# First full version of the fused patch-tokenizer, linear-attention and top-2 expert block, written with explicit semaphores and per-engine hardware loops

A Trainium2 kernel in raw Bass, reviewed for correctness before it was run.

## The reference

~~~python
import numpy as np
import jax
import jax.numpy as jnp
def _softmax(x, axis=-1):
    return jax.nn.softmax(x, axis=axis)
def _gelu(x):
    return jax.nn.gelu(x, approximate=True)
def _silu(x):
    return jax.nn.silu(x)
def _sigmoid(x):
    return jax.nn.sigmoid(x)
def _layernorm(x, axis=-1, eps=1e-05):
    m = jnp.mean(x, axis=axis, keepdims=True)
    v = jnp.var(x, axis=axis, keepdims=True)
    return (x - m) / jnp.sqrt(v + eps)
def _scatter_add(tgt, idx, src, axis=0):
    return tgt.at[idx].add(src)
def _segment_sum(src, seg, n):
    return jax.ops.segment_sum(src, seg, n)
kernel_name = 'mk_early_fusion_d1_tok_img512_r4_22b54b'
def setup_inputs(seed: int=0):
    np.random.seed(seed)
    _w = jnp.asarray
    def _rec_inputs():
        import jax
        import jax.numpy as jnp
        _rk = jax.random.key(seed)
        x = -0.000356955 + 1 * jax.random.normal(jax.random.fold_in(_rk, 1), (8, 3, 112, 112), jnp.float32)
        txt = -0.000284838 + 0.576988 * jax.random.normal(jax.random.fold_in(_rk, 2), (8, 128, 128), jnp.float32)
        return (x, txt)
    x, txt = _rec_inputs()
    def _L0_tok_setup():
        import jax, jax.numpy as jnp
        import numpy as np
        IMG = 112
        P = 16
        C = 3
        D = 128
        DC = 8
        DS = 4
        NH = IMG // P
        NPATCH = NH * NH
        PDIM = C * P * P
        BATCH = 32
        EPS = 1e-05
        key = jax.random.key(seed)
        ks = jax.random.split(key, 10)
        def lin(k, fan_in, shape):
            bound = 1.0 / np.sqrt(fan_in)
            return jax.random.uniform(k, shape, jnp.float32, -bound, bound)
        return {'images': jax.random.normal(ks[0], (BATCH, C, IMG, IMG), jnp.float32), 'W_patch': lin(ks[1], PDIM, (PDIM, D)), 'b_patch': jnp.zeros((D,), jnp.float32), 'pos_embed': jax.random.normal(ks[2], (1, NPATCH, D), jnp.float32) * 0.02, 'W_coord': lin(ks[3], D, (D, DC)), 'b_coord': jnp.zeros((DC,), jnp.float32), 'W_spinor': lin(ks[4], D, (D, DS)), 'b_spinor': jnp.zeros((DS,), jnp.float32), 'W_embed': lin(ks[5], DC, (DC, D)), 'b_embed': jnp.zeros((D,), jnp.float32), 'ln_gamma': jnp.ones((D,), jnp.float32), 'ln_beta': jnp.zeros((D,), jnp.float32), 'W_out': lin(ks[6], D, (D, D)), 'b_out': jnp.zeros((D,), jnp.float32)}
    _L0_tok_all = _L0_tok_setup()
    _L0_tok_in = {k: v for k, v in _L0_tok_all.items() if k in ('W_patch', 'b_patch', 'pos_embed', 'W_coord', 'b_coord', 'W_spinor', 'b_spinor', 'W_embed', 'b_embed', 'ln_gamma', 'ln_beta', 'W_out', 'b_out')}
    del _L0_tok_all
    def _L0_attn_setup():
        import jax, jax.numpy as jnp
        import numpy as np
        import math
        D_MODEL = 128
        NUM_HEADS = 8
        LN_EPS = 1e-05
        key = jax.random.key(seed)
        ks = jax.random.split(key, 8)
        B, L, D = (2, 512, D_MODEL)
        x = jax.random.normal(ks[0], (B, L, D), dtype=jnp.float32)
        s = 0.02
        return {'x': x, 'W_qkv': jax.random.normal(ks[1], (D, 3 * D), dtype=jnp.float32) * s, 'b_qkv': jnp.zeros((3 * D,), dtype=jnp.float32), 'W_out': jax.random.normal(ks[2], (D, D), dtype=jnp.float32) * s, 'b_out': jnp.zeros((D,), dtype=jnp.float32), 'decay_logits': jnp.zeros((NUM_HEADS,), dtype=jnp.float32), 'ln_g': jnp.ones((D,), dtype=jnp.float32), 'ln_b': jnp.zeros((D,), dtype=jnp.float32)}
    _L0_attn_all = _L0_attn_setup()
    _L0_attn_in = {k: v for k, v in _L0_attn_all.items() if k in ('W_qkv', 'b_qkv', 'W_out', 'b_out', 'decay_logits', 'ln_g', 'ln_b')}
    del _L0_attn_all
    def _L0_ffn_setup():
        import jax, jax.numpy as jnp
        import numpy as np
        B, S, D = (32, 128, 128)
        E, H, O, K = (8, 512, 128, 2)
        key = jax.random.key(seed)
        ks = jax.random.split(key, 5)
        sc = lambda k, shape, scale: jax.random.normal(k, shape, jnp.float32) * scale
        return {'x': sc(ks[0], (B, S, D), 1.0), 'attn_w': sc(ks[1], (D, 1), 0.05), 'attn_b': jnp.zeros((1,), jnp.float32), 'gate_w': sc(ks[2], (D, E), 0.05), 'gate_b': jnp.zeros((E,), jnp.float32), 'w1': sc(ks[3], (E, D, H), 0.02), 'b1': jnp.zeros((E, H), jnp.float32), 'w2': sc(ks[4], (E, H, O), 0.02), 'b2': jnp.zeros((E, O), jnp.float32)}
    _L0_ffn_all = _L0_ffn_setup()
    _L0_ffn_in = {k: v for k, v in _L0_ffn_all.items() if k in ('attn_w', 'attn_b', 'gate_w', 'gate_b', 'w1', 'b1', 'w2', 'b2')}
    del _L0_ffn_all
    return {'x': x, 'txt': txt, 'L0_tok_W_patch': _L0_tok_in['W_patch'], 'L0_tok_b_patch': _L0_tok_in['b_patch'], 'L0_tok_pos_embed': _L0_tok_in['pos_embed'], 'L0_tok_W_coord': _L0_tok_in['W_coord'], 'L0_tok_b_coord': _L0_tok_in['b_coord'], 'L0_tok_W_spinor': _L0_tok_in['W_spinor'], 'L0_tok_b_spinor': _L0_tok_in['b_spinor'], 'L0_tok_W_embed': _L0_tok_in['W_embed'], 'L0_tok_b_embed': _L0_tok_in['b_embed'], 'L0_tok_ln_gamma': _L0_tok_in['ln_gamma'], 'L0_tok_ln_beta': _L0_tok_in['ln_beta'], 'L0_tok_W_out': _L0_tok_in['W_out'], 'L0_tok_b_out': _L0_tok_in['b_out'], 'L0_attn_W_qkv': _L0_attn_in['W_qkv'], 'L0_attn_b_qkv': _L0_attn_in['b_qkv'], 'L0_attn_W_out': _L0_attn_in['W_out'], 'L0_attn_b_out': _L0_attn_in['b_out'], 'L0_attn_decay_logits': _L0_attn_in['decay_logits'], 'L0_attn_ln_g': _L0_attn_in['ln_g'], 'L0_attn_ln_b': _L0_attn_in['ln_b'], 'L0_ffn_attn_w': _L0_ffn_in['attn_w'], 'L0_ffn_attn_b': _L0_ffn_in['attn_b'], 'L0_ffn_gate_w': _L0_ffn_in['gate_w'], 'L0_ffn_gate_b': _L0_ffn_in['gate_b'], 'L0_ffn_w1': _L0_ffn_in['w1'], 'L0_ffn_b1': _L0_ffn_in['b1'], 'L0_ffn_w2': _L0_ffn_in['w2'], 'L0_ffn_b2': _L0_ffn_in['b2']}
def reference(x, txt, L0_tok_W_patch, L0_tok_b_patch, L0_tok_pos_embed, L0_tok_W_coord, L0_tok_b_coord, L0_tok_W_spinor, L0_tok_b_spinor, L0_tok_W_embed, L0_tok_b_embed, L0_tok_ln_gamma, L0_tok_ln_beta, L0_tok_W_out, L0_tok_b_out, L0_attn_W_qkv, L0_attn_b_qkv, L0_attn_W_out, L0_attn_b_out, L0_attn_decay_logits, L0_attn_ln_g, L0_attn_ln_b, L0_ffn_attn_w, L0_ffn_attn_b, L0_ffn_gate_w, L0_ffn_gate_b, L0_ffn_w1, L0_ffn_b1, L0_ffn_w2, L0_ffn_b2):
    import jax
    import jax.numpy as jnp
    def _L0_tok_ref(images, W_patch, b_patch, pos_embed, W_coord, b_coord, W_spinor, b_spinor, W_embed, b_embed, ln_gamma, ln_beta, W_out, b_out):
        import jax, jax.numpy as jnp
        import numpy as np
        IMG = 112
        P = 16
        C = 3
        D = 128
        DC = 8
        DS = 4
        NH = IMG // P
        NPATCH = NH * NH
        PDIM = C * P * P
        BATCH = 32
        EPS = 1e-05
        B = images.shape[0]
        patches = images.reshape(B, C, NH, P, NH, P)
        patches = patches.transpose(0, 2, 4, 1, 3, 5).reshape(B, NPATCH, PDIM)
        x = patches @ W_patch + b_patch + pos_embed
        coords = x @ W_coord + b_coord
        spinor = x @ W_spinor + b_spinor
        K0 = jnp.sum(spinor * spinor, axis=-1)
        x_manifold = coords @ W_embed + b_embed
        x_enh = x_manifold * K0[..., None] + x
        mu = jnp.mean(x_enh, axis=-1, keepdims=True)
        var = jnp.mean(jnp.square(x_enh - mu), axis=-1, keepdims=True)
        x_norm = (x_enh - mu) * jax.lax.rsqrt(var + EPS) * ln_gamma + ln_beta
        return x_norm @ W_out + b_out
    def _L0_attn_ref(x, W_qkv, b_qkv, W_out, b_out, decay_logits, ln_g, ln_b):
        import jax, jax.numpy as jnp
        import numpy as np
        import math
        D_MODEL = 128
        NUM_HEADS = 8
        LN_EPS = 1e-05
        B, L, D = x.shape
        H = NUM_HEADS
        E = D // H
        qkv = x @ W_qkv + b_qkv
        q, k, v = jnp.split(qkv, 3, axis=-1)
        q = q.reshape(B, L, H, E)
        k = k.reshape(B, L, H, E)
        v = v.reshape(B, L, H, E)
        q = (jax.nn.elu(q) + 1.0) / math.sqrt(E)
        k = jax.nn.elu(k) + 1.0
        lam = 0.99 + 0.01 * jax.nn.sigmoid(decay_logits)
        lam = lam.reshape(1, 1, H, 1)
        idx = jnp.arange(L, dtype=jnp.float32).reshape(1, L, 1, 1)
        decay_k = lam ** (-idx)
        decay_q = lam ** idx
        k_d = k * decay_k
        kv = jnp.einsum('blhe,blhf->blhef', k_d, v)
        mem = jnp.cumsum(kv, axis=1)
        k_sum = jnp.cumsum(k_d, axis=1)
        q_d = q * decay_q
        num = jnp.einsum('blhe,blhef->blhf', q_d, mem)
        den = jnp.einsum('blhe,blhe->blh', q_d, k_sum)[..., None] + 1e-06
        out = (num / den).reshape(B, L, D)
        out = out @ W_out + b_out
        mu = jnp.mean(out, axis=-1, keepdims=True)
        var = jnp.var(out, axis=-1, keepdims=True)
        return (out - mu) / jnp.sqrt(var + LN_EPS) * ln_g + ln_b
    def _L0_ffn_ref(x, attn_w, attn_b, gate_w, gate_b, w1, b1, w2, b2):
        import jax, jax.numpy as jnp
        import numpy as np
        B, S, D = (32, 128, 128)
        E, H, O, K = (8, 512, 128, 2)
        scores = x @ attn_w + attn_b
        aw = jax.nn.softmax(scores, axis=1)
        pooled = jnp.sum(x * aw, axis=1)
        gates = jax.nn.softmax(pooled @ gate_w + gate_b, axis=-1)
        _, idx = jax.lax.top_k(gates, K)
        mask = jnp.sum(jax.nn.one_hot(idx, E, dtype=gates.dtype), axis=-2)
        g = gates * mask
        g = g / (jnp.sum(g, axis=-1, keepdims=True) + 1e-09)
        h = jax.nn.gelu(jnp.einsum('bsd,edh->ebsh', x, w1) + b1[:, None, None, :], approximate=False)
        eo = jax.nn.gelu(jnp.einsum('ebsh,eho->ebso', h, w2) + b2[:, None, None, :], approximate=False)
        return jnp.einsum('ebso,be->bso', eo, g)
    h = _L0_tok_ref(x, L0_tok_W_patch, L0_tok_b_patch, L0_tok_pos_embed, L0_tok_W_coord, L0_tok_b_coord, L0_tok_W_spinor, L0_tok_b_spinor, L0_tok_W_embed, L0_tok_b_embed, L0_tok_ln_gamma, L0_tok_ln_beta, L0_tok_W_out, L0_tok_b_out)
    h = jnp.concatenate([h, txt], axis=1)
    h = h + _L0_attn_ref(_layernorm(h, axis=-1), L0_attn_W_qkv, L0_attn_b_qkv, L0_attn_W_out, L0_attn_b_out, L0_attn_decay_logits, L0_attn_ln_g, L0_attn_ln_b)
    h = h + _L0_ffn_ref(_layernorm(h, axis=-1), L0_ffn_attn_w, L0_ffn_attn_b, L0_ffn_gate_w, L0_ffn_gate_b, L0_ffn_w1, L0_ffn_b1, L0_ffn_w2, L0_ffn_b2)
    return h
_drawn_inputs = setup_inputs
def setup_inputs(seed=0):
    import zlib
    import numpy as np
    out = dict(_drawn_inputs(seed))
    spreads = {'L0_tok_b_patch': (0.0, 0.1),
     'L0_tok_b_coord': (0.0, 0.281),
     'L0_tok_b_spinor': (0.0, 0.347),
     'L0_tok_b_embed': (0.0, 0.1),
     'L0_tok_ln_gamma': (1.0, 0.2),
     'L0_tok_ln_beta': (0.0, 0.1),
     'L0_tok_b_out': (0.0, 0.1),
     'L0_attn_b_qkv': (0.0, 0.1),
     'L0_attn_b_out': (0.0, 0.1),
     'L0_attn_decay_logits': (0.0, 0.8),
     'L0_attn_ln_g': (1.0, 0.2),
     'L0_attn_ln_b': (0.0, 0.1),
     'L0_ffn_gate_b': (0.0, 0.8),
     'L0_ffn_b1': (0.0, 0.8),
     'L0_ffn_b2': (0.0, 0.1)}
    factors = {'L0_tok_pos_embed': 5.663, 'L0_ffn_attn_w': 6.902, 'L0_ffn_w1': 3.426, 'L0_ffn_w2': 3.215}
    for name, (base, spread) in spreads.items():
        noise = np.random.default_rng([zlib.crc32(name.encode()), seed]).standard_normal(out[name].shape)
        drawn = base * np.exp(spread * noise) if base else spread * noise
        out[name] = jnp.asarray(drawn.astype(out[name].dtype))
    for name, factor in factors.items():
        out[name] = (out[name] * factor).astype(out[name].dtype)
    return out
~~~

## The kernel

A first version; none has passed the check yet.

The kernel keeps the feature dimension on the 128 partitions and runs tokenizer, decayed linear attention, layer norms and gated experts in one pass, with all activations resident in SBUF. The cumulative attention becomes masked score blocks: zero-padded per-head queries let one 128-row contraction produce each head's scores, split into a 128-key block and a 49-key block. Only the two selected experts per batch are evaluated; the Pool engine copies each chosen expert's weights into a ring of four fixed slots. Long-lived buffers are reused by aliasing, and per-engine loops with register wait values keep the program small.

~~~python
from contextlib import ExitStack
import numpy as np
import concourse.bass as bass
from concourse import mybir
F32 = mybir.dt.float32
I32 = mybir.dt.int32
U32 = mybir.dt.uint32
ALU = mybir.AluOpType
ACT = mybir.ActivationFunctionType
AX_X = mybir.AxisListType.X
BATCH, CHANNELS, IMAGE, PATCH = 8, 3, 112, 16
GRID = IMAGE // PATCH
PATCHES = GRID * GRID
PATCH_DIM = CHANNELS * PATCH * PATCH
PATCH_CHUNKS = PATCH_DIM // 128
TEXT = 128
D = 128
COORDS, SPINOR = 8, 4
SPINOR_AT = 32
SEQ = PATCHES + TEXT
COLS = BATCH * SEQ
TOK_COLS = BATCH * PATCHES
HEADS = 8
HEAD = D // HEADS
EXPERTS, HIDDEN, TOP = 8, 512, 2
HID_CHUNKS = HIDDEN // 128
EPS = 1e-5
PER = 2
GROUPS = BATCH // PER
GC = PER * SEQ
BANK = 512
LO = 128
HI = SEQ - LO
UNITS = BATCH * TOP
MATS = [("coord_spinor", D), ("embed", D), ("tok_out", D), ("qkv", 3 * D), ("attn_out", D), ("gate", EXPERTS),
        ("bias_v", D), ("bias_gate", EXPERTS), ("pos", PATCHES),
        ("ones_mean", D), ("spinor_sum", D), ("block_ones", D), ("causal", LO), ("position", SEQ),
        ("diag", BATCH * TOP)]
VECS = ["b_patch", "b_coord_spinor", "b_embed", "tok_gamma", "tok_beta", "b_tok_out", "b_q", "b_k", "b_attn_out",
        "decay", "attn_gamma", "attn_beta", "pool_w", "pool_b"]
AT = {}
for _name, _n in MATS + [(_v, 1) for _v in VECS]:
    AT[_name] = (sum(n for _, n in AT.values()), _n)
PARAM_COLS = sum(n for _, n in AT.values())
W1_AT, W2_AT, B1_AT, B2_AT = 0, HIDDEN, 2 * HIDDEN, 2 * HIDDEN + HID_CHUNKS
EXPERT_COLS = B2_AT + 1
def build(nc, patches, text, w_patch, params, experts, out):
    ctx = ExitStack()
    with ctx:
        def sb(name, shape, dt=F32):
            return ctx.enter_context(nc.sbuf_tensor(name, shape, dt))
        def sem(name):
            return ctx.enter_context(nc.semaphore(name))
        prm = sb("prm", [128, PARAM_COLS])
        patch_in = sb("patch_in", [128, PATCH_CHUNKS, TOK_COLS])
        patch_w = sb("patch_w", [128, PATCH_CHUNKS, D])
        expert_w = sb("expert_w", [128, EXPERTS, EXPERT_COLS])
        x_tok = sb("x_tok", [128, TOK_COLS])
        coord_spin = sb("coord_spin", [128, TOK_COLS])
        manifold = patch_in[:, 0, :]
        x_enh = patch_in[:, 1, :]
        tok_c = patch_in[:, 2, :]
        tok_sq = patch_in[:, 3, :]
        tok_rstd = patch_in[:, 4, :]
        tok_n = patch_in[:, 5, :]
        h = sb("h", [128, COLS])
        h_beta = sb("h_beta", [128, COLS])
        centered = sb("centered", [128, COLS])
        squares = sb("squares", [128, COLS])
        rstd = sb("rstd", [128, COLS])
        xn = sb("xn", [128, COLS])
        q_exp = sb("q_exp", [128, COLS])
        q_pos = sb("q_pos", [128, COLS])
        q_elu = sb("q_elu", [128, COLS])
        k_exp = sb("k_exp", [128, COLS])
        k_pos = sb("k_pos", [128, COLS])
        k_elu = sb("k_elu", [128, COLS])
        q_dec = sb("q_dec", [128, COLS])
        k_dec = sb("k_dec", [128, COLS])
        k_sum = k_exp
        h1 = q_dec
        logvar = k_pos
        qk_sum = k_pos
        den = q_exp
        rden = q_pos
        att = q_elu
        q_heads = sb("q_heads", [128, HEADS, COLS])
        decay_q = sb("decay_q", [128, SEQ])
        decay_k = sb("decay_k", [128, SEQ])
        ones = sb("ones", [128, SEQ])
        lam = sb("lam", [128, 8])
        w_out_c = sb("w_out_c", [128, D])
        out_stat = sb("out_stat", [128, 4])
        pool_w128 = sb("pool_w128", [128, 128])
        eps_col = sb("eps_col", [128, 2])
        x_fix = [sb(f"x_fix{p}", [128, SEQ]) for p in range(2)]
        k_fix = [sb(f"k_fix{p}", [128, SEQ]) for p in range(2)]
        v_lo = [sb(f"v_lo{p}", [128, HEADS, 2 * HEAD]) for p in range(2)]
        v_hi = [sb(f"v_hi{p}", [128, HEADS, 2 * HEAD]) for p in range(2)]
        s_lo = [sb(f"s_lo{p}", [128, HEADS, SEQ]) for p in range(2)]
        s_hi = [sb(f"s_hi{p}", [HI, HEADS, HI]) for p in range(2)]
        attn_x = k_exp
        pool_exp = squares
        score_max = sb("score_max", [128, BATCH])
        score_shift = sb("score_shift", [128, BATCH])
        score_bias = sb("score_bias", [128, BATCH])
        exp_sum = sb("exp_sum", [128, BATCH])
        exp_rsum = sb("exp_rsum", [128, BATCH])
        pooled_raw = sb("pooled_raw", [128, BATCH])
        pooled = sb("pooled", [128, BATCH])
        scratch = sb("scratch", [128, SEQ])
        gl = sb("gl", [BATCH, 8, EXPERTS])
        gate_idx = sb("gate_idx", [BATCH, EXPERTS], U32)
        gate_cat = sb("gate_cat", [BATCH, 2, TOP])
        gate_rows = sb("gate_rows", [BATCH, 2, UNITS])
        gate_all = sb("gate_all", [128, UNITS])
        expert_of = sb("expert_of", [1, UNITS], I32)
        w_fix = [q_heads[:, k, 0:EXPERT_COLS] for k in range(4)]
        hid = [q_heads[:, 4 + k, 0:HID_CHUNKS * SEQ].rearrange("p (c l) -> p c l", c=HID_CHUNKS) for k in range(2)]
        eo = [sb(f"eo{k}", [128, SEQ]) for k in range(2)]
        acc = sb("acc", [128, SEQ])
        out_sb = k_elu
        ps = ctx.enter_context(nc.psum_tensor("ps", [128, 8 * BANK], F32))
        def P(name):
            at, n = AT[name]
            return prm[:, at:at + n]
        def bank(k, n=GC, rows=slice(0, 128), at=0):
            return ps[rows, k * BANK + at:k * BANK + at + n]
        def gbank(g, k=0):
            return ps[:, bass.ds(g * BANK + k * BANK, GC)]
        def gcols(t, g):
            return t[:, bass.ds(g * GC, GC)]
        def bcols(t, b):
            return t[:, bass.ds(b * SEQ, SEQ)]
        names = """patches_loaded params_loaded text_loaded experts_loaded
            embed_done x_ready coords_done coord_spin_ready manifold_done manifold_ready enh_mul enh_ready
            tok_mean_done tok_centered tok_squared tok_var_done tok_log tok_rstd_ready tok_mul tok_normed tok_out_done
            tok_in_h h_beta_ready
            ln1_mean_done ln1_centered ln1_squared ln1_var_done ln1_log ln1_rstd_ready ln1_normed
            ln3_mean_done ln3_centered ln3_squared ln3_var_done ln3_log ln3_rstd_ready ln3_normed
            out_done out_centered out_var_done out_log out_rstd_ready out_mul h1_ready
            setup_vec setup_act setup_pool w_out_c_ready bias_mean_done decay_ready
            q_done k_done q_exp_ready k_exp_ready k_pos_ready q_elu_ready k_elu_ready q_dec_ready k_dec_ready
            q_heads_loaded k_sum_ready qk_sum_ready den_done den_ready rden_ready
            fix_ready v_done v_ready lo_done lo_masked lo_copied hi_done hi_masked av_done att_ready
            score_done score_max_ready score_shift_ready score_bias_ready pool_exp_ready pooled_step pooled_ready
            gate_done gate_step gate_exp_ready gate_rows_ready gate_bcast_done gates_ready
            w_fixed up_done hid_ready down_done eo_ready acc_ready batch_out out_stored""".split()
        S = {n: sem(n) for n in names}
        def w(eng, name, value):
            eng.wait_ge(S[name], value)
        block = ctx.enter_context(nc.Block())
        @block.sync
        def _(sp):
            sp.dma_start(patch_w[:], w_patch).then_inc(S["patches_loaded"], 16)
            sp.dma_start(patch_in[:], patches).then_inc(S["patches_loaded"], 16)
            h_text = h[:, :].rearrange("p (b l) -> p b l", b=BATCH)[:, :, PATCHES:SEQ]
            sp.dma_start(h_text, text).then_inc(S["text_loaded"], 16)
            sp.dma_start(expert_w[:], experts).then_inc(S["experts_loaded"], 16)
            w(sp, "setup_pool", 1)
            with sp.Fori(0, GROUPS) as g:
                at = sp.snap(g * GC)
                w(sp, "q_dec_ready", g + 1)
                for hd in range(HEADS):
                    rows = slice(HEAD * hd, HEAD * hd + HEAD)
                    sp.dma_start(q_heads[rows, hd, bass.ds(at, GC)],
                                 q_dec[rows, bass.ds(at, GC)]).then_inc(S["q_heads_loaded"], 16)
            with sp.Fori(0, BATCH) as b:
                at = sp.snap(b * SEQ)
                w(sp, "batch_out", b + 1)
                sp.dma_start(out[:, bass.ds(at, SEQ)], out_sb[:, bass.ds(at, SEQ)]).then_inc(S["out_stored"], 16)
            w(sp, "out_stored", 16 * BATCH)
        @block.gpsimd
        def _(pool):
            nc.gpsimd.memset(q_heads[:], 0.0).then_inc(S["setup_pool"], 1)
            w(pool, "text_loaded", 16)
            w(pool, "tok_in_h", 1)
            w(pool, "params_loaded", 16)
            nc.gpsimd.tensor_scalar(h_beta[:], h[:], P("attn_beta"), None, ALU.add).then_inc(S["h_beta_ready"], 1)
            w(pool, "decay_ready", 3)
            with pool.Fori(0, GROUPS) as g:
                for src, dec, dst, got, made in ((q_elu, decay_q, q_dec, "q_elu_ready", "q_dec_ready"),
                                                 (k_elu, decay_k, k_dec, "k_elu_ready", "k_dec_ready")):
                    w(pool, got, g + 1)
                    nc.gpsimd.tensor_tensor(gcols(dst, g).rearrange("p (b l) -> p b l", b=PER),
                                            gcols(src, g).rearrange("p (b l) -> p b l", b=PER),
                                            dec[:, :].unsqueeze(1).to_broadcast([128, PER, SEQ]),
                                            ALU.mult).then_inc(S[made], 1)
            with pool.Fori(0, GROUPS) as g:
                w(pool, "k_sum_ready", (g + 1) * PER)
                nc.gpsimd.tensor_tensor(gcols(qk_sum, g), gcols(q_dec, g), gcols(k_sum, g),
                                        ALU.mult).then_inc(S["qk_sum_ready"], 1)
            def fix(b, p):
                nc.gpsimd.tensor_copy(x_fix[p][:], bcols(xn, b)).then_inc(S["fix_ready"], 1)
                nc.gpsimd.tensor_copy(k_fix[p][:], bcols(k_dec, b)).then_inc(S["fix_ready"], 1)
            w(pool, "ln1_normed", GROUPS)
            w(pool, "k_dec_ready", GROUPS)
            fix(0, 0)
            fix(1, 1)
            with pool.Fori(1, GROUPS) as i:
                for p in range(2):
                    w(pool, "hi_done", i * 2 + (p - 1))
                    fix(i * 2 + p, p)
            def fetch(u, k):
                e = pool.value_load(expert_of[0:1, bass.ds(u, 1)], min_val=0, max_val=EXPERTS - 1)
                nc.gpsimd.tensor_copy(
                    w_fix[k], expert_w[:, bass.ds(e, 1), :].rearrange("p a n -> p (a n)")
                ).then_inc(S["w_fixed"], 1)
            w(pool, "experts_loaded", 16)
            w(pool, "gates_ready", 2)
            for k in range(4):
                fetch(k, k)
            with pool.Fori(1, UNITS // 4) as i:
                for k in range(4):
                    w(pool, "eo_ready", i * 4 + (k - 3))
                    fetch(i * 4 + k, k)
        @block.scalar
        def _(act):
            nc.scalar.dma_start(prm[:], params).then_inc(S["params_loaded"], 16)
            nc.scalar.preload_act_table_set("natural_log_exp_and_others")
            w(act, "params_loaded", 16)
            nc.scalar.activation(lam[:, 0:1], P("decay"), ACT.Exp, scale=-1.0).then_inc(S["setup_act"], 1)
            w(act, "setup_vec", 7)
            nc.scalar.activation(lam[:, 4:5], lam[:, 3:4], ACT.Ln).then_inc(S["setup_act"], 1)
            w(act, "setup_act", 2)
            nc.scalar.mul(lam[:, 5:6], lam[:, 4:5], -1.0).then_inc(S["setup_act"], 1)
            w(act, "setup_act", 3)
            nc.scalar.activation(decay_q[:], P("position"), ACT.Exp, scale=lam[:, 4:5]).then_inc(S["decay_ready"], 1)
            nc.scalar.activation(decay_k[:], P("position"), ACT.Exp, scale=lam[:, 5:6]).then_inc(S["decay_ready"], 1)
            w(act, "coords_done", 1)
            nc.scalar.activation(coord_spin[0:COORDS, :], bank(1, TOK_COLS, slice(0, COORDS)), ACT.Identity,
                                 bias=P("b_coord_spinor")[0:COORDS, :]).then_inc(S["coord_spin_ready"], 1)
            sp_rows = slice(SPINOR_AT, SPINOR_AT + SPINOR)
            nc.scalar.activation(coord_spin[sp_rows, :], bank(1, TOK_COLS, sp_rows), ACT.Square,
                                 bias=P("b_coord_spinor")[sp_rows, :]).then_inc(S["coord_spin_ready"], 1)
            w(act, "manifold_done", 1)
            nc.scalar.activation(manifold, bank(2, TOK_COLS), ACT.Identity,
                                 bias=P("b_embed")).then_inc(S["manifold_ready"], 1)
            w(act, "tok_centered", 1)
            nc.scalar.activation(tok_sq, tok_c, ACT.Square).then_inc(S["tok_squared"], 1)
            w(act, "tok_var_done", 1)
            nc.scalar.activation(tok_sq, bank(5, TOK_COLS), ACT.Ln, bias=eps_col[:, 0:1]).then_inc(S["tok_log"], 1)
            w(act, "tok_log", 1)
            nc.scalar.activation(tok_rstd, tok_sq, ACT.Exp, scale=-0.5).then_inc(S["tok_rstd_ready"], 1)
            def squares_of(ln):
                with act.Fori(0, GROUPS) as g:
                    w(act, ln + "_centered", g + 1)
                    nc.scalar.activation(gcols(squares, g), gcols(centered, g),
                                         ACT.Square).then_inc(S[ln + "_squared"], 1)
            def rstd_of(ln):
                with act.Fori(0, GROUPS) as g:
                    w(act, ln + "_var_done", g + 1)
                    nc.scalar.activation(gcols(logvar, g), gbank(g, 4), ACT.Ln,
                                         bias=eps_col[:, 0:1]).then_inc(S[ln + "_log"], 1)
                    w(act, ln + "_log", g + 1)
                    nc.scalar.activation(gcols(rstd, g), gcols(logvar, g), ACT.Exp,
                                         scale=-0.5).then_inc(S[ln + "_rstd_ready"], 1)
            squares_of("ln1")
            rstd_of("ln1")
            with act.Fori(0, GROUPS) as g:
                w(act, "q_done", g + 1)
                nc.scalar.activation(gcols(q_exp, g), gbank(g), ACT.Exp, bias=P("b_q")).then_inc(S["q_exp_ready"], 1)
                nc.scalar.activation(gcols(q_pos, g), gbank(g), ACT.Relu, bias=P("b_q")).then_inc(S["q_exp_ready"], 1)
                w(act, "k_done", g + 1)
                nc.scalar.activation(gcols(k_exp, g), gbank(g, 4), ACT.Exp,
                                     bias=P("b_k")).then_inc(S["k_exp_ready"], 1)
            with act.Fori(0, GROUPS) as g:
                w(act, "den_done", g + 1)
                nc.scalar.activation(gcols(den, g), gbank(g), ACT.Identity,
                                     bias=eps_col[:, 1:2]).then_inc(S["den_ready"], 1)
            def copy_lo(b, p):
                for pair in range(HEADS // 2):
                    w(act, "lo_masked", b * 4 + (pair + 1))
                    nc.scalar.activation(
                        s_lo[p][:, 2 * pair:2 * pair + 2, LO:SEQ],
                        bank(pair).rearrange("p (a l) -> p a l", a=2)[:, :, LO:SEQ],
                        ACT.Copy).then_inc(S["lo_copied"], 1)
            copy_lo(0, 0)
            copy_lo(1, 1)
            with act.Fori(1, GROUPS) as i:
                for p in range(2):
                    w(act, "av_done", i * 2 + (p - 1))
                    copy_lo(i * 2 + p, p)
            with act.Fori(0, GROUPS) as g:
                w(act, "out_done", g + 1)
                nc.scalar.activation(gcols(squares, g), gbank(g), ACT.Square,
                                     bias=out_stat[:, 3:4]).then_inc(S["out_centered"], 1)
                nc.scalar.activation(gcols(centered, g), gbank(g), ACT.Identity,
                                     bias=out_stat[:, 3:4]).then_inc(S["out_centered"], 1)
            rstd_of("out")
            squares_of("ln3")
            rstd_of("ln3")
            w(act, "score_bias_ready", 1)
            with act.Fori(0, BATCH) as b:
                nc.scalar.activation(
                    bcols(pool_exp, b),
                    ps[:, bass.ds((b // PER) * BANK + (b % PER) * SEQ, SEQ)],
                    ACT.Exp, bias=score_bias[:, bass.ds(b, 1)],
                    accum_out=exp_sum[:, bass.ds(b, 1)]).then_inc(S["pool_exp_ready"], 1)
            w(act, "gate_step", 2)
            nc.scalar.activation(gl[:, 2, :], gl[:, 0, :], ACT.Exp, bias=gl[:, 1, 0:1],
                                 accum_out=gl[:, 1, 1:2]).then_inc(S["gate_exp_ready"], 1)
            nc.scalar.preload_act_table(ACT.Gelu)
            def gelu_hidden(u, k):
                if not isinstance(u, int) or u >= 2:
                    w(act, "down_done", u - 1)
                for c in range(HID_CHUNKS):
                    if c % 2 == 0:
                        w(act, "up_done", u * 2 + (c // 2 + 1))
                    ins = nc.scalar.activation(hid[k % 2][:, c, :], bank(2 * (k % 2) + c // 2, SEQ, at=(c % 2) * SEQ),
                                               ACT.Gelu, bias=w_fix[k][:, B1_AT + c:B1_AT + c + 1])
                    ins.then_inc(S["hid_ready"], 1)
            def gelu_out(u, k):
                w(act, "down_done", u + 1)
                if not isinstance(u, int) or u >= 2:
                    w(act, "acc_ready", u - 1)
                nc.scalar.activation(eo[k % 2][:], bank(4 + k % 2, SEQ), ACT.Gelu,
                                     bias=w_fix[k][:, B2_AT:B2_AT + 1]).then_inc(S["eo_ready"], 1)
            gelu_hidden(0, 0)
            for k in range(3):
                gelu_hidden(k + 1, k + 1)
                gelu_out(k, k)
            with act.Fori(1, UNITS // 4) as i:
                for k in range(4):
                    gelu_hidden(i * 4 + k, k)
                    gelu_out(i * 4 + (k - 1), (k + 3) % 4)
            gelu_out(UNITS - 1, 3)
        @block.vector
        def _(dve):
            dve.memset(eps_col[:, 0:1], EPS).then_inc(S["setup_vec"], 1)
            dve.memset(eps_col[:, 1:2], 1e-6).then_inc(S["setup_vec"], 1)
            dve.memset(ones[:], 1.0).then_inc(S["setup_vec"], 1)
            dve.memset(coord_spin[:], 0.0).then_inc(S["setup_vec"], 1)
            w(dve, "setup_act", 1)
            dve.tensor_scalar(lam[:, 1:2], lam[:, 0:1], 1.0, None, ALU.add).then_inc(S["setup_vec"], 1)
            w(dve, "setup_vec", 5)
            dve.reciprocal(lam[:, 2:3], lam[:, 1:2]).then_inc(S["setup_vec"], 1)
            w(dve, "setup_vec", 6)
            dve.tensor_scalar(lam[:, 3:4], lam[:, 2:3], 0.01, 0.99, ALU.mult, ALU.add).then_inc(S["setup_vec"], 1)
            w(dve, "embed_done", 1)
            dve.scalar_tensor_tensor(
                out=x_tok[:, :].rearrange("p (b n) -> p b n", b=BATCH),
                in0=bank(0, TOK_COLS).rearrange("p (b n) -> p b n", b=BATCH), scalar=P("b_patch"),
                in1=P("pos").unsqueeze(1).to_broadcast([128, BATCH, PATCHES]),
                op0=ALU.add, op1=ALU.add).then_inc(S["x_ready"], 1)
            for p in range(2):
                dve.memset(v_lo[p][:], 0.0).then_inc(S["setup_vec"], 1)
                dve.memset(v_hi[p][:], 0.0).then_inc(S["setup_vec"], 1)
            w(dve, "manifold_ready", 1)
            dve.tensor_tensor(manifold, manifold, bank(3, TOK_COLS), ALU.mult).then_inc(S["enh_mul"], 1)
            w(dve, "enh_mul", 1)
            dve.tensor_tensor(x_enh, manifold, x_tok[:], ALU.add).then_inc(S["enh_ready"], 1)
            dve.reduce_sum(out_stat[:, 0:1], P("attn_out"), axis=AX_X).then_inc(S["w_out_c_ready"], 1)
            w(dve, "w_out_c_ready", 1)
            dve.tensor_scalar(out_stat[:, 1:2], out_stat[:, 0:1], 1.0 / D, None, ALU.mult).then_inc(S["w_out_c_ready"], 1)
            w(dve, "w_out_c_ready", 2)
            dve.tensor_scalar(w_out_c[:], P("attn_out"), out_stat[:, 1:2], None,
                              ALU.subtract).then_inc(S["w_out_c_ready"], 1)
            w(dve, "tok_mean_done", 1)
            dve.tensor_tensor(tok_c, x_enh, bank(4, TOK_COLS), ALU.subtract).then_inc(S["tok_centered"], 1)
            w(dve, "decay_ready", 2)
            dve.tensor_scalar(decay_q[:], decay_q[:], float(HEAD) ** -0.5, None, ALU.mult).then_inc(S["decay_ready"], 1)
            dve.tensor_scalar(pool_w128[:], ones[:, 0:128], P("pool_w"), None, ALU.mult).then_inc(S["w_out_c_ready"], 1)
            w(dve, "bias_mean_done", 1)
            dve.tensor_tensor(out_stat[:, 3:4], P("b_attn_out"), bank(6, 1), ALU.subtract)\
               .then_inc(S["w_out_c_ready"], 1)
            w(dve, "tok_rstd_ready", 1)
            dve.tensor_tensor(tok_n, tok_c, tok_rstd, ALU.mult).then_inc(S["tok_mul"], 1)
            w(dve, "tok_mul", 1)
            dve.tensor_scalar(tok_n, tok_n, P("tok_gamma"), P("tok_beta"), ALU.mult, ALU.add)\
               .then_inc(S["tok_normed"], 1)
            w(dve, "tok_out_done", 1)
            h_tok = h[:, :].rearrange("p (b l) -> p b l", b=BATCH)[:, :, 0:PATCHES]
            dve.tensor_scalar(h_tok, bank(7, TOK_COLS).rearrange("p (b n) -> p b n", b=BATCH),
                              P("b_tok_out"), None, ALU.add).then_inc(S["tok_in_h"], 1)
            def center(ln, src):
                with dve.Fori(0, GROUPS) as g:
                    w(dve, ln + "_mean_done", g + 1)
                    dve.tensor_tensor(gcols(centered, g), gcols(src, g), gbank(g),
                                      ALU.subtract).then_inc(S[ln + "_centered"], 1)
            def normalize(ln, dst):
                with dve.Fori(0, GROUPS) as g:
                    w(dve, ln + "_rstd_ready", g + 1)
                    dve.tensor_tensor(gcols(dst, g), gcols(centered, g), gcols(rstd, g),
                                      ALU.mult).then_inc(S[ln + "_normed"], 1)
            w(dve, "text_loaded", 16)
            center("ln1", h)
            normalize("ln1", xn)
            with dve.Fori(0, GROUPS) as g:
                w(dve, "q_exp_ready", g * 2 + 2)
                dve.scalar_tensor_tensor(out=gcols(q_elu, g), in0=gcols(q_exp, g), scalar=1.0, in1=gcols(q_pos, g),
                                         op0=ALU.min, op1=ALU.add).then_inc(S["q_elu_ready"], 1)
                w(dve, "k_exp_ready", g + 1)
                dve.tensor_scalar(gcols(k_pos, g), gbank(g, 4), P("b_k"), 0.0, ALU.add, ALU.max)\
                   .then_inc(S["k_pos_ready"], 1)
                w(dve, "k_pos_ready", g + 1)
                dve.scalar_tensor_tensor(out=gcols(k_elu, g), in0=gcols(k_exp, g), scalar=1.0, in1=gcols(k_pos, g),
                                         op0=ALU.min, op1=ALU.add).then_inc(S["k_elu_ready"], 1)
            w(dve, "q_dec_ready", GROUPS)
            w(dve, "k_dec_ready", GROUPS)
            with dve.Fori(0, BATCH) as b:
                dve.tensor_tensor_scan(bcols(k_sum, b), ones[:], bcols(k_dec, b), 0.0,
                                       ALU.mult, ALU.add).then_inc(S["k_sum_ready"], 1)
            with dve.Fori(0, GROUPS) as g:
                w(dve, "den_ready", g + 1)
                dve.reciprocal(gcols(rden, g), gcols(den, g)).then_inc(S["rden_ready"], 1)
            w(dve, "rden_ready", GROUPS)
            def masks(b, p):
                w(dve, "v_done", b + 1)
                for rows, at, dst in ((128, 0, v_lo[p]), (HI, D, v_hi[p])):
                    heads = dst[0:rows, :, :].rearrange("p (j r) c -> p j (r c)", r=2)
                    for r in range(2):
                        src = bank(5, D, slice(0, rows), at).rearrange("p (j r c) -> p j r c", r=2, c=HEAD)[:, :, r, :]
                        bias = P("bias_v")[0:rows, :].rearrange("p (j r c) -> p j r c", r=2, c=HEAD)[:, :, r, :]
                        dve.tensor_tensor(heads[:, :, 3 * HEAD * r:3 * HEAD * r + HEAD], src, bias,
                                          ALU.add).then_inc(S["v_ready"], 1)
                for pair in range(HEADS // 2):
                    w(dve, "lo_done", b * 4 + (pair + 1))
                    dve.tensor_tensor(s_lo[p][:, 2 * pair:2 * pair + 2, 0:LO],
                                      bank(pair).rearrange("p (a l) -> p a l", a=2)[:, :, 0:LO],
                                      P("causal").unsqueeze(1).to_broadcast([128, 2, LO]),
                                      ALU.mult).then_inc(S["lo_masked"], 1)
                w(dve, "hi_done", b + 1)
                dve.tensor_tensor(s_hi[p][:], bank(4, HEADS * HI, slice(0, HI)).rearrange("p (a l) -> p a l", a=HEADS),
                                  P("causal")[0:HI, 0:HI].unsqueeze(1).to_broadcast([HI, HEADS, HI]),
                                  ALU.mult).then_inc(S["hi_masked"], 1)
            def divide(b, p):
                w(dve, "av_done", b + 1)
                dve.tensor_tensor(bcols(att, b), bank(6 + p, SEQ), bcols(rden, b), ALU.mult)\
                   .then_inc(S["att_ready"], 1)
            masks(0, 0)
            masks(1, 1)
            divide(0, 0)
            with dve.Fori(1, GROUPS) as i:
                for p in range(2):
                    masks(i * 2 + p, p)
                    divide(i * 2 + (p - 1), 1 - p)
            divide(BATCH - 1, 1)
            w(dve, "h_beta_ready", 1)
            with dve.Fori(0, GROUPS) as g:
                w(dve, "out_rstd_ready", g + 1)
                dve.tensor_tensor(gcols(attn_x, g), gcols(centered, g), gcols(rstd, g),
                                  ALU.mult).then_inc(S["out_mul"], 1)
                w(dve, "out_mul", g + 1)
                dve.scalar_tensor_tensor(out=gcols(h1, g), in0=gcols(attn_x, g), scalar=P("attn_gamma"),
                                         in1=gcols(h_beta, g), op0=ALU.mult, op1=ALU.add).then_inc(S["h1_ready"], 1)
            center("ln3", h1)
            normalize("ln3", xn)
            with dve.Fori(0, GROUPS) as g:
                w(dve, "score_done", g + 1)
                dve.reduce_max(score_max[:, bass.ds(g * PER, PER)], gbank(g).rearrange("p (b l) -> p b l", b=PER),
                               axis=AX_X).then_inc(S["score_max_ready"], 1)
            w(dve, "score_max_ready", GROUPS)
            dve.tensor_scalar(score_shift[:], score_max[:], P("pool_b"), None, ALU.add)\
               .then_inc(S["score_shift_ready"], 1)
            w(dve, "score_shift_ready", 1)
            dve.tensor_scalar(score_bias[:], score_shift[:], -1.0, P("pool_b"), ALU.mult, ALU.add)\
               .then_inc(S["score_bias_ready"], 1)
            w(dve, "ln3_normed", GROUPS)
            with dve.Fori(0, BATCH) as b:
                w(dve, "pool_exp_ready", b + 1)
                dve.scalar_tensor_tensor(out=bcols(attn_x, b), in0=bcols(xn, b), scalar=1.0, in1=bcols(pool_exp, b),
                                         op0=ALU.mult, op1=ALU.mult,
                                         accum_out=pooled_raw[:, bass.ds(b, 1)]).then_inc(S["pooled_step"], 1)
            dve.reciprocal(exp_rsum[:], exp_sum[:]).then_inc(S["pooled_step"], 1)
            w(dve, "pooled_step", BATCH + 1)
            dve.tensor_tensor(pooled[:], pooled_raw[:], exp_rsum[:], ALU.mult).then_inc(S["pooled_ready"], 1)
            w(dve, "gate_done", 1)
            dve.tensor_tensor(gl[:, 0, :], bank(4, EXPERTS, slice(0, BATCH)), P("bias_gate")[0:BATCH, :], ALU.add)\
               .then_inc(S["gate_step"], 1)
            w(dve, "gate_step", 1)
            dve.tensor_reduce(gl[:, 1, 0:1], gl[:, 0, :], axis=AX_X, op=ALU.max, negate=True)\
               .then_inc(S["gate_step"], 1)
            w(dve, "gate_exp_ready", 1)
            dve.reciprocal(gl[:, 1, 2:3], gl[:, 1, 1:2]).then_inc(S["gate_step"], 1)
            w(dve, "gate_step", 3)
            dve.tensor_scalar(gl[:, 3, :], gl[:, 2, :], gl[:, 1, 2:3], None, ALU.mult).then_inc(S["gate_step"], 1)
            w(dve, "gate_step", 4)
            dve.max(gl[:, 4, :], gl[:, 3, :]).then_inc(S["gate_step"], 1)
            w(dve, "gate_step", 5)
            dve.max_index(gate_idx[:], gl[:, 4, :], gl[:, 3, :]).then_inc(S["gate_step"], 1)
            dve.tensor_tensor(gl[:, 1, 3:4], gl[:, 4, 0:1], gl[:, 4, 1:2], ALU.add).then_inc(S["gate_step"], 1)
            w(dve, "gate_step", 7)
            dve.tensor_scalar(gl[:, 1, 4:5], gl[:, 1, 3:4], 1e-9, None, ALU.add).then_inc(S["gate_step"], 1)
            dve.tensor_copy(gate_cat[:, 1, :], gate_idx[:, 0:TOP]).then_inc(S["gate_step"], 1)
            w(dve, "gate_step", 9)
            dve.reciprocal(gl[:, 1, 5:6], gl[:, 1, 4:5]).then_inc(S["gate_step"], 1)
            w(dve, "gate_step", 10)
            dve.tensor_scalar(gate_cat[:, 0, :], gl[:, 4, 0:TOP], gl[:, 1, 5:6], None, ALU.mult)\
               .then_inc(S["gate_step"], 1)
            w(dve, "gate_step", 11)
            for kind in range(2):
                dve.tensor_tensor(gate_rows[:, kind, :].rearrange("p (b s) -> p b s", s=TOP),
                                  P("diag")[0:BATCH, :].rearrange("p (b s) -> p b s", s=TOP),
                                  gate_cat[:, kind, :].unsqueeze(1).to_broadcast([BATCH, BATCH, TOP]),
                                  ALU.mult).then_inc(S["gate_rows_ready"], 1)
            w(dve, "gate_bcast_done", 1)
            dve.tensor_copy(gate_all[:], bank(5, UNITS)).then_inc(S["gates_ready"], 1)
            dve.tensor_copy(expert_of[:], bank(5, UNITS, slice(0, 1), at=UNITS)).then_inc(S["gates_ready"], 1)
            w(dve, "gates_ready", 2)
            with dve.Fori(0, BATCH) as b:
                w(dve, "eo_ready", b * 2 + 1)
                dve.scalar_tensor_tensor(out=acc[:], in0=eo[0][:], scalar=gate_all[:, bass.ds(b * 2, 1)],
                                         in1=bcols(h1, b), op0=ALU.mult, op1=ALU.add).then_inc(S["acc_ready"], 1)
                w(dve, "acc_ready", b * 2 + 1)
                w(dve, "eo_ready", b * 2 + 2)
                dve.scalar_tensor_tensor(out=bcols(out_sb, b), in0=eo[1][:], scalar=gate_all[:, bass.ds(b * 2 + 1, 1)],
                                         in1=acc[:], op0=ALU.mult, op1=ALU.add).then_inc(S["acc_ready"], 1)
                w(dve, "acc_ready", b * 2 + 2)
                dve.nop().then_inc(S["batch_out"], 1)
        @block.tensor
        def _(pe):
            def mm(*args, **kw):
                return nc.tensor.matmul(*args, **kw)
            w(pe, "patches_loaded", 32)
            for c in range(PATCH_CHUNKS):
                last = mm(bank(0, TOK_COLS), patch_w[:, c, :], patch_in[:, c, :], start=(c == 0),
                          stop=(c == PATCH_CHUNKS - 1))
            last.then_inc(S["embed_done"], 1)
            w(pe, "params_loaded", 16)
            w(pe, "x_ready", 1)
            mm(bank(1, TOK_COLS), P("coord_spinor"), x_tok[:], start=True, stop=True).then_inc(S["coords_done"], 1)
            w(pe, "setup_vec", 4)
            w(pe, "coord_spin_ready", 2)
            mm(bank(2, TOK_COLS), P("embed"), coord_spin[:], start=True, stop=True)
            mm(bank(3, TOK_COLS), P("spinor_sum"), coord_spin[:], start=True, stop=True)\
                .then_inc(S["manifold_done"], 1)
            mm(bank(6, 1), P("ones_mean"), P("b_attn_out"), start=True, stop=True).then_inc(S["bias_mean_done"], 1)
            w(pe, "enh_ready", 1)
            mm(bank(4, TOK_COLS), P("ones_mean"), x_enh, start=True, stop=True).then_inc(S["tok_mean_done"], 1)
            w(pe, "tok_squared", 1)
            mm(bank(5, TOK_COLS), P("ones_mean"), tok_sq, start=True, stop=True).then_inc(S["tok_var_done"], 1)
            w(pe, "tok_normed", 1)
            mm(bank(7, TOK_COLS), P("tok_out"), tok_n, start=True, stop=True).then_inc(S["tok_out_done"], 1)
            def stat(src, ready, k, done, per=1):
                with pe.Fori(0, GROUPS) as g:
                    if ready:
                        w(pe, ready, g * per + per)
                    mm(gbank(g, k), P("ones_mean"), gcols(src, g), start=True, stop=True).then_inc(S[done], 1)
            w(pe, "text_loaded", 16)
            w(pe, "tok_in_h", 1)
            stat(h, None, 0, "ln1_mean_done")
            stat(squares, "ln1_squared", 4, "ln1_var_done")
            qkv = P("qkv")
            with pe.Fori(0, GROUPS) as g:
                w(pe, "ln1_normed", g + 1)
                mm(gbank(g), qkv[:, 0:D], gcols(xn, g), start=True, stop=True).then_inc(S["q_done"], 1)
                mm(gbank(g, 4), qkv[:, D:2 * D], gcols(xn, g), start=True, stop=True).then_inc(S["k_done"], 1)
            with pe.Fori(0, GROUPS) as g:
                w(pe, "qk_sum_ready", g + 1)
                mm(gbank(g), P("block_ones"), gcols(qk_sum, g), start=True, stop=True).then_inc(S["den_done"], 1)
            def scores(b, p, first=False):
                w(pe, "fix_ready", b * 2 + 2)
                if not first:
                    w(pe, "v_ready", b * 4)
                mm(bank(5, D), x_fix[p][:, 0:LO], qkv[:, 2 * D:3 * D], start=True, stop=True)
                mm(bank(5, D, slice(0, HI), at=D), x_fix[p][:, LO:SEQ], qkv[:, 2 * D:3 * D], start=True,
                   stop=True).then_inc(S["v_done"], 1)
                for pair in range(HEADS // 2):
                    if not first:
                        w(pe, "lo_masked", b * 4 + (pair - 3))
                        w(pe, "lo_copied", b * 4 + (pair - 3))
                    mm(bank(pair), k_fix[p][:, 0:LO], q_heads[:, 2 * pair:2 * pair + 2, bass.ds(b * SEQ, SEQ)],
                       start=True, stop=True).then_inc(S["lo_done"], 1)
                if not first:
                    w(pe, "hi_masked", b)
                mm(bank(4, HEADS * HI, slice(0, HI)), k_fix[p][:, LO:SEQ],
                   q_heads[:, :, bass.ds(b * SEQ + LO, HI)], start=True, stop=True).then_inc(S["hi_done"], 1)
            def values(b, p):
                w(pe, "v_ready", b * 4 + 4)
                w(pe, "lo_masked", b * 4 + 4)
                w(pe, "lo_copied", b * 4 + 4)
                w(pe, "hi_masked", b + 1)
                if not isinstance(b, int) or b >= 2:
                    w(pe, "att_ready", b - 1)
                for r in range(2):
                    for vals, scs, rows, at in ((v_lo[p], s_lo[p], 128, 0), (v_hi[p], s_hi[p], HI, LO)):
                        for j in range(HEADS // 2):
                            hd = 2 * j + r
                            last = mm(bank(6 + p, SEQ - at, slice(32 * j, 32 * j + 32), at=at),
                                      vals[0:rows, hd, :], scs[0:rows, hd, :],
                                      start=(r == 0 and at == 0), stop=(r == 1 and at > 0))
                last.then_inc(S["av_done"], 1)
            w(pe, "setup_vec", 11)
            w(pe, "q_heads_loaded", 16 * HEADS * GROUPS)
            w(pe, "den_ready", GROUPS)
            scores(0, 0, first=True)
            scores(1, 1)
            values(0, 0)
            with pe.Fori(1, GROUPS) as i:
                for p in range(2):
                    scores(i * 2 + p, p)
                    values(i * 2 + (p - 1), 1 - p)
            values(BATCH - 1, 1)
            w(pe, "w_out_c_ready", 5)
            with pe.Fori(0, GROUPS) as g:
                w(pe, "att_ready", g * 2 + 2)
                mm(gbank(g), w_out_c[:], gcols(att, g), start=True, stop=True).then_inc(S["out_done"], 1)
            stat(squares, "out_centered", 4, "out_var_done", per=2)
            stat(h1, "h1_ready", 0, "ln3_mean_done")
            stat(squares, "ln3_squared", 4, "ln3_var_done")
            with pe.Fori(0, GROUPS) as g:
                w(pe, "ln3_normed", g + 1)
                mm(gbank(g), pool_w128[:], gcols(xn, g), start=True, stop=True).then_inc(S["score_done"], 1)
            w(pe, "pooled_ready", 1)
            mm(bank(4, EXPERTS, slice(0, BATCH)), pooled[:], P("gate"), start=True, stop=True)\
                .then_inc(S["gate_done"], 1)
            w(pe, "gate_rows_ready", 2)
            mm(bank(5, 2 * UNITS), ones[0:BATCH, 0:128], gate_rows[:, :, :].rearrange("p k n -> p (k n)"),
               start=True, stop=True).then_inc(S["gate_bcast_done"], 1)
            def up(u, k):
                w(pe, "w_fixed", u + 1)
                if not isinstance(u, int) or u >= 2:
                    w(pe, "hid_ready", u * 4 - 4)
                b = u // TOP
                for c in range(HID_CHUNKS):
                    last = mm(bank(2 * (k % 2) + c // 2, SEQ, at=(c % 2) * SEQ),
                              w_fix[k][:, W1_AT + 128 * c:W1_AT + 128 * (c + 1)], bcols(xn, b), start=True, stop=True)
                    if c % 2:
                        last.then_inc(S["up_done"], 1)
            def down(u, k):
                w(pe, "hid_ready", u * 4 + 4)
                if not isinstance(u, int) or u >= 2:
                    w(pe, "eo_ready", u - 1)
                for c in range(HID_CHUNKS):
                    last = mm(bank(4 + k % 2, SEQ), w_fix[k][:, W2_AT + 128 * c:W2_AT + 128 * (c + 1)],
                              hid[k % 2][:, c, :], start=(c == 0), stop=(c == HID_CHUNKS - 1))
                last.then_inc(S["down_done"], 1)
            up(0, 0)
            for k in range(3):
                up(k + 1, k + 1)
                down(k, k)
            with pe.Fori(1, UNITS // 4) as i:
                for k in range(4):
                    up(i * 4 + k, k)
                    down(i * 4 + (k - 1), (k + 3) % 4)
            down(UNITS - 1, 3)
def _param_array(t):
    prm = np.zeros((128, PARAM_COLS), np.float32)
    def put(name, a, row=0):
        at, n = AT[name]
        a = np.asarray(a, np.float32)
        a = a[:, None] if a.ndim == 1 else a
        prm[row:row + a.shape[0], at:at + a.shape[1]] = a
    at, _ = AT["coord_spinor"]
    put("coord_spinor", t["L0_tok_W_coord"])
    prm[:, at + SPINOR_AT:at + SPINOR_AT + SPINOR] = t["L0_tok_W_spinor"]
    put("embed", t["L0_tok_W_embed"])
    put("tok_out", t["L0_tok_W_out"])
    put("qkv", t["L0_attn_W_qkv"])
    put("attn_out", t["L0_attn_W_out"])
    put("gate", t["L0_ffn_gate_w"])
    put("bias_v", np.broadcast_to(t["L0_attn_b_qkv"][2 * D:], (128, D)))
    put("bias_gate", np.broadcast_to(t["L0_ffn_gate_b"], (128, EXPERTS)))
    put("pos", t["L0_tok_pos_embed"][0].T)
    put("ones_mean", np.full((128, D), 1.0 / D))
    put("spinor_sum", np.ones((SPINOR, D)), SPINOR_AT)
    head_of = np.arange(D) // HEAD
    put("block_ones", head_of[:, None] == head_of[None, :])
    put("causal", np.arange(LO)[None, :] >= np.arange(128)[:, None])
    put("position", np.broadcast_to(np.arange(SEQ), (128, SEQ)))
    put("diag", np.repeat(np.eye(BATCH), TOP, axis=1))
    put("b_patch", t["L0_tok_b_patch"])
    put("b_coord_spinor", t["L0_tok_b_coord"])
    put("b_coord_spinor", t["L0_tok_b_spinor"], SPINOR_AT)
    put("b_embed", t["L0_tok_b_embed"])
    put("tok_gamma", t["L0_tok_ln_gamma"])
    put("tok_beta", t["L0_tok_ln_beta"])
    put("b_tok_out", t["L0_tok_b_out"])
    put("b_q", t["L0_attn_b_qkv"][:D])
    put("b_k", t["L0_attn_b_qkv"][D:2 * D])
    put("b_attn_out", t["L0_attn_b_out"])
    put("decay", np.repeat(t["L0_attn_decay_logits"], HEAD))
    put("attn_gamma", t["L0_attn_ln_g"])
    put("attn_beta", t["L0_attn_ln_b"])
    put("pool_w", t["L0_ffn_attn_w"])
    put("pool_b", np.broadcast_to(t["L0_ffn_attn_b"], (128,)))
    return prm
def kernel(**inputs):
    import concourse.bacc as _bacc
    from concourse.bass_utils import run_bass_kernel_spmd as _run
    t = {k: np.asarray(v) for k, v in inputs.items()}
    patches = t["x"].reshape(BATCH, CHANNELS, GRID, PATCH, GRID, PATCH).transpose(1, 3, 5, 0, 2, 4)
    arrays = {
        "patches": patches.reshape(PATCH_CHUNKS, 128, TOK_COLS).transpose(1, 0, 2),
        "text": t["txt"].transpose(2, 0, 1),
        "w_patch": t["L0_tok_W_patch"].reshape(PATCH_CHUNKS, 128, D).transpose(1, 0, 2),
        "params": _param_array(t),
        "experts": np.concatenate([
            t["L0_ffn_w1"].transpose(1, 0, 2),
            t["L0_ffn_w2"].reshape(EXPERTS, HID_CHUNKS, 128, D).transpose(2, 0, 1, 3).reshape(128, EXPERTS, HIDDEN),
            t["L0_ffn_b1"].reshape(EXPERTS, HID_CHUNKS, 128).transpose(2, 0, 1),
            t["L0_ffn_b2"].T[:, :, None]], axis=2),
    }
    nc = _bacc.Bacc("TRN2", target_bir_lowering=False, num_devices=1)
    arrays = {k: np.ascontiguousarray(a) for k, a in arrays.items()}
    args = [nc.dram_tensor(k, a.shape, mybir.dt.from_np(a.dtype), kind="ExternalInput").ap()
            for k, a in arrays.items()]
    out = nc.dram_tensor("out", (D, COLS), F32, kind="ExternalOutput").ap()
    build(nc, *args, out)
    r = _run(nc, [arrays], core_ids=[0])
    return np.ascontiguousarray(r.results[0]["out"].reshape(D, BATCH, SEQ).transpose(1, 2, 0))
~~~

## The check

The check is the build for the chip, then a run in the instruction-level simulator with its race detector on. The run must end, and the outputs must be finite and agree with the reference within bounds. The ways it can end:

A. it passes
B. a data race: two accesses to the same memory (SBUF, PSUM or DRAM) that nothing orders, a PSUM bank conflict among them
C. a semaphore race: a wait that different increments can meet, or an increment or clear that is not ordered with a wait and can change what the wait sees
D. deadlock or hang: instructions wait on each other for ever, whether the build finds the cycle, the simulator stops, or the run times out
E. NaN or inf turns up in an output or on the way
F. wrong values: finite, but they differ from the reference by more than the check allows
G. a read of memory that was never written or still holds another tile's data, or an access out of bounds
H. the build refuses the kernel: no space, an operand or instruction that the hardware rules do not allow, or a check of the builder such as low-precision accumulation
I. the chip stops the program with an error

## The review, before the run

**Space.** The fp32 columns sum to about 52,150 per partition, or 208.6 KB. The Trainium skill's SBUF page leaves about 208 KiB (213 KB), so it fits with roughly 4 KB over. PSUM is one 8-bank tensor, and there are about 96 semaphores.

**Tokenizer.**
- `manifold`, `x_enh`, `tok_*` overlay `patch_in`. They are written only after `embed_done`, reached through `x_ready` and `manifold_done`.
- DVE's read of its own `x_tok` is ordered through PE's wait on `x_ready`, then `manifold_ready`.
- Rows of `coord_spin` that ACT does not write are zeroed. ACT waits `setup_vec` 7, past the fourth memset.
- DVE reads parameters without a direct wait, but `setup_act` 1 follows `params_loaded`.
- `h` is filled by DMA and DVE in disjoint columns. PE, Pool and DVE wait for both parts.

**Shared counters.** `decay_ready` gets two increments from ACT. DVE waits for 2 and adds the third, and Pool waits 3. `patches_loaded` (32), `q_heads_loaded` (512) and `out_stored` (128) are awaited only at their totals, so no partial DMA count is trusted.

**Attention ring.**
- PE order is scores 0, scores 1, values 0, then scores b followed by values b−1.
- Bank 5 is rewritten after `v_ready` b·4. Banks 0–3 wait `lo_masked` and `lo_copied` at (b−1)·4+pair+1. Bank 4 waits `hi_masked` b. Banks 6 and 7 wait `att_ready` b−1.
- ACT's copy of a pair waits for DVE's mask of that pair, so the two never read one bank together.
- `s_lo[p]` and `v_lo[p]` are rewritten after `av_done` b−1, through `divide` on DVE and directly on ACT.
- `fix` for b waits `hi_done` b−1, so `scores(b-2)` has finished reading.
- Walking b = 0..7 finds no cycle.

**Values accumulation.** Even heads fill columns 0–15 of `v_lo` and odd heads 16–31, giving PSUM row 16·hd+c. In each 32-row quadrant, `start=(r == 0 and at == 0)` covers all 177 columns, and the other three matmuls add. By the skill's PSUM page, clearing goes by bank and quadrant, so the four j blocks do not disturb each other. Two completed `start=True` groups in bank 5 or an FFN bank lose bits, not data.

**Aliases.**
- `h1` over `q_dec`: the DMA readers are covered by `q_heads_loaded`, then `v_done`.
- `att` over `q_elu`: DVE waits `q_dec_ready`.
- `attn_x` over `k_exp`, `logvar` over `k_pos` and `out_sb` over `k_elu` are each ordered by earlier chains.
- `w_fix` and `hid` over `q_heads` begin after `gates_ready`, long after the last score matmul.

**Experts.**
- `fetch(u)` waits `eo_ready` u−3, so unit u−4 has finished with that slot.
- `up` waits `hid_ready` 4(u−1). `gelu_hidden` waits `down_done` u−1. `down` waits `eo_ready` u−1. `gelu_out` waits `acc_ready` u−1.
- Each is exactly unit u−2's release. Units 0–15 advance without a cycle.
- The increment on `dve.nop()` follows a wait on `acc_ready` 2b+2, so the data has landed.

**Same-engine reads.** `lam`, `logvar`, `enh_mul`, `tok_mul`, `out_mul`, `rden_ready`, `gate_step` and `pooled_step` all have their own waits.

**Numerics.** min(exp,1)+relu equals elu+1. The 1/4 sits in `decay_q`. Decays stay below about 6. Centred `w_out_c` and bias give the centred output. Expert indices are small integers, exact through the ones matmul. The patch, weight and bias layouts match the reference.

**Least trust.** What remains is builder acceptance.
- The `values` matmuls write at `slice(32 * j, 32 * j + 32)`, including partition 96, with no explicit tile position. The skill's TensorE page allows starts at 0/32/64/96.
- `score_bias[:, bass.ds(b, 1)]` and `gate_all[:, bass.ds(b * 2, 1)]` are scalar pointers at register addresses.
- `b // PER`, `b % PER` and `u // TOP` need register arithmetic.
- The last `stop` covers only columns 128–176.
- `accum_out` on `scalar_tensor_tensor` must sum although `op1` is mult.

None contradicts a stated rule.

A 0.53, B 0.07, C 0.03, D 0.04, E 0.02, F 0.08, G 0.03, H 0.18, I 0.02

Forecast: A

## The result

The version passed the check.

## Why

The pass shows that the build accepted the kernel, that the race detector found nothing, and that the values agreed. There is no earlier try and no run with a part left out. The reasons below come from reading the code, and every slip named is not run.

**PSUM banks read by two engines.** ACT and DVE both read the key bank `gbank(g, 4)`. DVE computes `k_pos` from it only after `w(dve, "k_exp_ready", g + 1)`, so ACT's Exp has finished. In the score blocks, `w(act, "lo_masked", b * 4 + (pair + 1))` makes ACT's copy of a pair follow DVE's mask of that pair. Waiting on `lo_done` there instead could have put two readers in one bank at once.

**Two expert chunks in one bank.** `up` increments `up_done` only where `c % 2`, after the second matmul of the bank. ACT waits `u * 2 + (c // 2 + 1)` on even chunks. An increment on the even chunk would have let ACT read the bank while PE still wrote its other half.

**Accumulation in `values`.** `start=(r == 0 and at == 0)` opens each 32-row quadrant over columns 0–176. The other three matmuls for that `j` add to it. The head pairs do not mix because `3 * HEAD * r` puts even heads in columns 0–15 and odd heads in 16–31 of zeroed tiles. `w(pe, "setup_vec", 11)` counts 4 + 3 + 4 increments. It covers those memsets before `v_done` can release DVE's writes. With `start=(r == 0)` the high-key matmul would have overwritten the low-key part on columns 128–176. It would also have cleared the bits of the whole bank in that quadrant, so the next low-key matmul would have overwritten columns 0–127 instead of adding to them.

**Attention ring.** `v_ready` counts four per batch and `lo_masked` four per batch, and the waits use the same factors. DVE runs `divide` for batch b−2 before `masks` for b, and that `divide` waits `av_done` b−1. So `s_lo[p]` and `v_lo[p]` are free by then. ACT has the same bound directly. Pool's `hi_done` wait of b−1 means that the score matmuls of b−2 are done with the `x_fix` and `k_fix` slot.

**Expert ring.** `fetch` for unit u waits `eo_ready` u−3, so unit u−4 has finished with its slot, including ACT's read of the last bias column `B2_AT`. A wait on `down_done` could have ended before that read.

**Aliases.** `h1` over `q_dec` is ordered behind the DMA readers through the total `16 * HEADS * GROUPS` = 512 on `q_heads_loaded`, which PE awaits before any score. Pool's read of `q_dec` for `qk_sum` is covered by `qk_sum_ready`, which leads through `den_done` to DVE's wait on `den_ready`. `w_fix` and `hid` over `q_heads` begin after `gates_ready`, which lies behind every score matmul.

**Space.** The columns total 52,149 fp32, or 208,596 bytes, against about 212,992. One more buffer of `COLS` columns needs 5,664 bytes and would not have fitted by that count.

**Numerics.** λ is at least 0.99, so `decay_k` reaches at most 0.99^−176, about 5.9. The reference's factored decay therefore needs no rescaling. Expert numbers pass through the ones matmul as integers 0–7.

The evidence does not settle how large the value margin was, or how close any batch's second and third gates lie. It also does not show which of these orders had slack in the simulated timing.

## On a chip

Nothing shown ran on a chip, so real timing and the chip's own results for `ACT.Exp`, `ACT.Ln` and `ACT.Gelu` stay open. The code makes one place sensitive: `dve.max` and `max_index` choose experts from computed gates, so a near tie could select another expert there. This rests on the code alone.

## The review in hindsight

The forecast was right. What decided it was the unit-by-unit reading of the two rings, above all "Each is exactly unit u−2's release" and "`fetch(u)` waits `eo_ready` u−3, so unit u−4 has finished with that slot". Together with the alias list, these closed the likeliest races and deadlocks with counts.

Builder acceptance was rightly left as the largest remaining doubt. Reading could not close it, and the pass answers each of the listed items for this build and the simulator.

There is one real gap. The review named the ACT and DVE ordering only for the score banks. It left out the key bank, where `w(dve, "k_exp_ready", g + 1)` does the same work. It left out the pooling-score banks too, where ACT's Exp follows DVE's `reduce_max` through `score_bias_ready`. It also left out the paired chunks in the expert banks, where the placement of the `up_done` increment matters. All three hold, but they belonged among the bank conflicts checked.

## What to carry to other kernels

In a kernel with explicit semaphores, list every PSUM bank that two engines touch, and find the wait that makes the second follow the first, reads against reads included. For each ring, turn the wait value into "which unit has surely finished", and check that this covers the slot's last reader, small bias reads among them. Where several matmuls share a bank, look at which of them carries the increment. Where the first matmul of a group clears bits, the clearing reaches the whole bank in the quadrants it writes, so check that no other matmul clears them again there before the group ends.
